# A change to a kernel

A Trainium2 kernel in Tile. Each change is traced through the code before it is run; then its result is given, and at the end why.

## The inputs

From the reference program:

~~~python
kernel_name = 'mk_seq_preln_d4_jaxref_r8_f404c4'
~~~

The reference program's inputs, by name, type and shape:

~~~text
L0_attn_x: float32 [8, 512, 128]
L0_attn_Wq: float32 [128, 128]
L0_attn_gq: float32 [128]
L0_attn_bq: float32 [128]
L0_attn_Wk: float32 [128, 128]
L0_attn_gk: float32 [128]
L0_attn_bk: float32 [128]
L0_attn_Wv: float32 [128, 128]
L0_attn_gv: float32 [128]
L0_attn_bv: float32 [128]
L0_attn_Wp: float32 [128, 128]
L0_attn_bp: float32 [128]
L0_ffn_Wm: float32 [128, 128]
L0_ffn_bm: float32 [128]
L0_ffn_expert_emb: float32 [16, 16]
L0_ffn_W1: float32 [16, 16, 64]
L0_ffn_b1: float32 [16, 64]
L0_ffn_W2: float32 [16, 64, 16]
L0_ffn_b2: float32 [16, 16]
L0_ffn_Wo: float32 [128, 128]
L0_ffn_bo: float32 [128]
L1_attn_w_qkv: float32 [384, 128]
L1_attn_w_out: float32 [128, 128]
L1_ffn_index_b: int32 [256]
L1_ffn_index_t: int32 [256]
L1_ffn_sw1: float32 [64, 128]
L1_ffn_sb1: float32 [64]
L1_ffn_sw2: float32 [64, 128]
L1_ffn_sb2: float32 [64]
L1_ffn_sw3: float32 [128, 64]
L1_ffn_sb3: float32 [128]
L1_ffn_s_ln_g: float32 [64]
L1_ffn_s_ln_b: float32 [64]
L1_ffn_sg_w: float32 [1, 128]
L1_ffn_sg_b: float32 [1]
L1_ffn_eg_w: float32 [8, 128]
L1_ffn_eg_b: float32 [8]
L1_ffn_exp_bias: float32 [8]
L1_ffn_ew1: float32 [8, 64, 128]
L1_ffn_eb1: float32 [8, 64]
L1_ffn_ew2: float32 [8, 64, 128]
L1_ffn_eb2: float32 [8, 64]
L1_ffn_ew3: float32 [8, 128, 64]
L1_ffn_eb3: float32 [8, 128]
L1_ffn_sel_ln_g: float32 [64]
L1_ffn_sel_ln_b: float32 [64]
L2_attn_q_w: float32 [16, 64, 128]
L2_attn_q_b: float32 [16, 1, 64]
L2_attn_k_w: float32 [16, 64, 128]
L2_attn_k_b: float32 [16, 1, 64]
L2_attn_v_w: float32 [16, 64, 128]
L2_attn_v_b: float32 [16, 1, 64]
L2_attn_l_w: float32 [128, 1024]
L2_attn_l_b: float32 [1, 128]
L2_ffn_expert_weights: float32 [1024, 2]
L2_ffn_expert_indices: int32 [1024, 2]
L2_ffn_w1_A: float32 [512, 128]
L2_ffn_w1_B: float32 [512, 512]
L2_ffn_w2_A: float32 [512, 512]
L2_ffn_w2_B: float32 [512, 128]
L3_attn_W1: float32 [128, 128]
L3_attn_W2: float32 [128, 128]
L3_attn_bias: float32 [128]
L3_attn_embeddings_table: float32 [21, 128]
L3_ffn_w_gate: float32 [352, 128]
L3_ffn_w_up: float32 [352, 128]
L3_ffn_w_down: float32 [128, 352]
~~~

## The kernel

This version passes the check below. Parts that the changes do not touch are left out, as marked.

~~~python
from types import SimpleNamespace
from contextlib import ExitStack, contextmanager
import numpy as np
import concourse.bacc as bacc
import concourse.bass as bass
import concourse.tile as tile
from concourse import mybir
from concourse.bass_utils import run_bass_kernel_spmd
F32 = mybir.dt.float32
I32 = mybir.dt.int32
U32 = mybir.dt.uint32
AF = mybir.ActivationFunctionType
ALU = mybir.AluOpType
AX = mybir.AxisListType
SYNC = mybir.DependencyInfo(mybir.DependencyClass.Sync, mybir.DependencyReason.DATA)
P = 128
D = 128
NB = 8
TB = 512
J = TB // P
# ... lines 21 to 24 left out
    ident = np.eye(P)
# ... lines 26 to 42 left out
def _layout(w):
# ... lines 44 to 86 left out
    blobs["f2"] = {
# ... lines 88 to 90 left out
        "w2b": _rows(w["L2_ffn_w2_B"]),
    }
    pad3 = np.zeros((32, D), np.float32)
    blobs["l3"] = {
        "w1": w["L3_attn_W1"],
# ... lines 96 to 102 stand in the diff
        "down": w["L3_ffn_w_down"],
    }
    blobs["rows"] = {
        "gates": np.concatenate([w["L1_ffn_eg_b"], w["L1_ffn_sg_b"]])[None, :],
        "eb1": w["L1_ffn_eb1"].reshape(1, 512),
# ... lines 108 to 122 left out
    arrays, spans = {}, {}
    for blob, parts in blobs.items():
        at, spans[blob] = 0, {}
# ... lines 126 to 128 left out
        arrays[blob] = np.ascontiguousarray(np.concatenate(list(parts.values()), 1))
    return arrays, spans
def body(ctx, tc, dram, spans, x_in, ib, it, ic, ei, out):
    nc = tc.nc
    const = ctx.enter_context(tc.tile_pool(name="const", bufs=1))
    resid = ctx.enter_context(tc.tile_pool(name="resid", bufs=1))
    stat = ctx.enter_context(tc.tile_pool(name="stat", bufs=3))
    norm = ctx.enter_context(tc.tile_pool(name="norm", bufs=2))
    banks = {}
    @contextmanager
    def psum(tags):
        with tc.tile_pool(
            name="psum", bufs=1, space=bass.MemoryType.PSUM, reuse_waits="tile"
# ... lines 142 to 144 left out
    def bank2():
        return banks["pool"].tile([P, 2, TB], F32, tag="two", name="ps2", bufs=banks["tags"]["two"])
    def bank3():
        return banks["pool"].tile([P, 3, TB], F32, tag="three", name="ps3", bufs=banks["tags"]["three"])
    def bank(tag="one"):
        if tag == "one" and "own" in banks:
            return banks["own"]
        return banks["pool"].tile([P, TB], F32, tag=tag, name="ps1", bufs=banks["tags"][tag])
    early = ExitStack()
    first = early.enter_context(tc.tile_pool(name="first", bufs=1))
    def load(blob, engine, pool=const):
        rows, cols = dram[blob].shape
        t = pool.tile([rows, cols], F32, tag=f"blob_{blob}", name=f"blob_{blob}")
        engine.dma_start(t, dram[blob])
        return {k: t[:, lo:hi] for k, (lo, hi) in spans[blob].items()}
# ... lines 160 to 165 left out
    rows = load("rows", nc.scalar, first)
# ... lines 167 to 174 left out
    for k, src in enumerate((ib, it)):
# ... lines 176 to 180 left out
    f2, a2 = {}, {}
    ident = c["ident"]
    ones = const.tile([1, P], F32, tag="ones", name="ones")
# ... lines 184 to 196 left out
    def mm(out_, lhs, rhs, start=True, stop=True):
        nc.tensor.matmul(out_, lhs, rhs, start=start, stop=stop)
    def by_token(terms, bias, width=D, tiles=J, by=None):
        ps = bank()
# ... lines 201 to 216 left out
    def add_to_residual(b, pv):
        nc.vector.tensor_tensor(x[b], x[b], pv, ALU.add)
    def cols(t, j):
        return t[:, j * P : (j + 1) * P]
    def layer0():
        with ExitStack() as st:
            once = st.enter_context(tc.tile_pool(name="f0c", bufs=1))
# ... lines 224 to 266 left out
            def stats(b):
                l0[b]["by"] = stats_of(x[b], J)
            def scale(b):
                l0[b]["xn"] = xn = norm.tile([P, J, D], F32, tag="xn", name="xn")
                nb, rs = l0[b]["by"]
                scaled(xn, x[b], (nb, rs), 3)
                r1, n1 = rs[:, 3:4], nb[:, 3:4]
                nc.gpsimd.tensor_scalar(xn[:, 3, :], x[b][:, 3, :], r1, n1, ALU.mult, ALU.add)
# ... lines 275 to 281 left out
                    nc.tensor.transpose(cols(ps, j), l0[b]["xn"][:, j, :], ident)
                l0[b]["xt"] = norm.tile([P, TB], F32, tag="xt", name="xt")
# ... lines 284 to 390 left out
            with (
                tc.tile_pool(name="a0h", bufs=1) as hp,
                tc.tile_pool(name="a0", bufs=2) as ap,
# ... lines 394 to 450 left out
                hm = wp.tile([P, 4, TB], F32, tag="hm", name="hm", bufs=3)
# ... lines 452 to 544 left out
                def fetch(done):
                    k = len(gs)
                    if k < 4 * NB and k // 4 in written and (k < 3 or 4 * (k - 2) <= done):
                        gs[k] = spread(k // 4, k % 4)
# ... lines 549 to 581 left out
    rest = first.tile([P, NT], F32, tag="rest", name="rest")
    at_col = const.tile([P, 2], F32, tag="at_col", name="at_col")
# ... lines 584 to 589 stand in the diff
        s6 = stat.tile([P, J, 6], F32, tag="s6", name="s6")
        mv = stat.tile([P, J, 2], F32, tag="mv", name="mv")
# ... lines 592 to 601 left out
    def scaled(dst, src, by, n, j0=0):
# ... lines 603 to 612 left out
    def stats(b):
        t[b]["by"] = stats_of(x[b], J)
    def scale(b, part=(0, J)):
        if part[0] == 0:
            t[b]["xn"] = norm.tile([P, J, D], F32, tag="xn", name="xn")
        scaled(t[b]["xn"], x[b], t[b]["by"], part[1], part[0])
    def turned(pool, tag, src, bufs=2):
        ps = bank()
        for j in range(J):
            nc.tensor.transpose(cols(ps, j), src[:, j, :], ident)
        dst = pool.tile([P, TB], F32, tag=tag, name=tag, bufs=bufs)
# ... lines 624 to 643 left out
        t[0]["xn"] = xn = norm.tile([P, J, D], F32, tag="xn", name="xn")
# ... lines 645 to 652 left out
        ps = bank()
        for j in range(J):
            nc.tensor.transpose(cols(ps, j), xn[:, j, :], ident)
        t[0]["xt"] = norm.tile([P, TB], F32, tag="xt", name="xt", bufs=2)
        nc.vector.tensor_copy(t[0]["xt"], ps)
        yield "V"
    def put_rows(b, pool, engine, tag=None):
        put = pool.tile([P, 4 if tag else 2, TB], F32, tag=tag or "put", name="put")
# ... lines 661 to 666 left out
        ps = bank()
        for _ in range(n):
# ... lines 669 to 677 left out
    def layer1():
        with tc.tile_pool(name="l1", bufs=2) as wp, tc.tile_pool(name="l1c", bufs=1) as once:
# ... lines 680 to 684 left out
                ex = wp.tile(shape, F32, tag=f"ex{tag}", name="ex")
# ... lines 686 to 838 left out
                    c_["row", m] = row = once.tile([P, D], F32, tag=f"row{m}", name="row")
# ... lines 840 to 846 left out
                    nc.tensor.transpose(cols(ps, m), c_["row", m], ident)
# ... lines 848 to 874 left out
                c_["one"] = one = once.tile(wide, F32, tag="one", name="one")
# ... lines 876 to 883 left out
                    at = wp.tile([P, 8], U32, tag="at", name="at")
# ... lines 885 to 1018 left out
            with tc.manual_schedule():
# ... lines 1020 to 1028 left out
                for k, name in enumerate(("eb1", "eb2")):
                    lo, hi = spans["rows"][name]
                    nc.sync.dma_start(ebs[:, k, :], dram["rows"][:, lo:hi].partition_broadcast(P))
                nought = once.tile([P, J, D], F32, tag="nought", name="nought")
                nc.gpsimd.memset(nought, 0.0)
                for b in range(1, NB):
# ... lines 1035 to 1040 stand in the diff
                            f(i + lag)
                gather(7)
# ... lines 1043 to 1112 left out
                xn = norm.tile([P, J, D], F32, tag="xn", name="xn")
# ... lines 1114 to 1122 left out
    I3 = 352
# ... lines 1124 to 1126 left out
    def fp4_scale(pool, src, blocks, bufs=1, room=None):
        shape = [P, blocks, 16]
# ... lines 1129 to 1132 left out
        a = pool.tile([P, room, 16], F32, tag=f"fa{room}", name="fa", bufs=bufs)[:, :blocks, :]
        nc.vector.tensor_reduce(sc, s3, AX.X, ALU.max, apply_absolute_value=True)
# ... lines 1135 to 1140 left out
    def fp4_round(pool, dst, sc, a, blocks, room=None):
        shape = [P, blocks, 16]
        room = room or blocks
        m = pool.tile([P, room, 16], F32, tag=f"fm{room}", name="fm")[:, :blocks, :]
# ... lines 1145 to 1149 left out
        nc.vector.tensor_tensor(a, a, m, ALU.subtract)
        nc.gpsimd.tensor_tensor(
            dst.rearrange("p (n k) -> p n k", k=16),
            a,
            sc.unsqueeze(2).to_broadcast(shape),
# ... lines 1155 to 1161 stand in the diff
            qb = wp.tile([P, 8], F32, tag="qb", name="qb", bufs=1)
            xts, vs_, qks, exs, outs, cts = {}, {}, {}, {}, {}, {}
            steps = {}
            def at(frame, hook, *fs):
                steps.setdefault((frame, hook), []).extend(fs)
# ... lines 1167 to 1169 left out
            def norm_steps(b, dst, bias=None, part=(0, J)):
                t = {}
                tiles = range(*part)
                js = slice(*part)
                def stats():
                    s6 = stat.tile([P, J, 6], F32, tag="s6", name="s6")
                    t["mv"] = mv = stat.tile([P, J, 2], F32, tag="mv", name="mv")
                    t["rs"] = rs = stat.tile([P, J], F32, tag="rs", name="rs")
                    for j in tiles:
                        nc.vector.bn_stats(s6[:, j, :], x[b][:, j, :])
                    for j in tiles:
                        nc.vector.bn_aggr(mv[:, j, :], s6[:, j, :])
                    t["nb"] = nb = stat.tile([P, J], F32, tag="nb", name="nb")
                    nc.vector.tensor_scalar(nb[:, js], mv[:, js, 0], -1.0, None, ALU.mult)
                    rstd_(rs[:, js], mv[:, js, 1])
                    nc.gpsimd.tensor_tensor(nb[:, js], nb[:, js], rs[:, js], ALU.mult)
                def scale():
                    rs, nb = t["rs"], t["nb"]
                    t["xn"] = xn = norm.tile([P, J, D], F32, tag="xn", name="xn")
# ... lines 1189 to 1206 left out
                        nc.tensor.transpose(cols(ps, j), t["xn"][:, j, :], ident)
# ... lines 1208 to 1210 left out
                def make():
                    xts[b] = wp.tile([P, TB], F32, tag="xt", name="xt")
                    return xts[b]
# ... lines 1214 to 1246 left out
            def mark(ins):
                m = nc.sync.nop(nofuse=True).ins
                tc.add_manual_dep(m, ins.name, SYNC)
                return m
            low, high = slice(0, 64), slice(64, P)
            def in_halves(first, second):
                def a():
                    m = mark(first()[-1])
                    def b():
                        tc.add_manual_dep(second()[0], m.name, SYNC)
                    return b
                return a
            def project(n):
# ... lines 1260 to 1269 left out
                def put(*args, **kw):
                    ins = nc.tensor.matmul(*args, **kw).ins
                    if after:
                        tc.add_manual_dep(ins, after.pop().name, SYNC)
                    return ins
# ... lines 1275 to 1311 left out
            def scores(n, half, between=lambda: None, more=()):
# ... lines 1313 to 1339 left out
                for kt in tiles:
                    ps, nm = made[kt]
                    ex[kt] = wp.tile([P, 2, TB], F32, tag="ex", name="ex", bufs=7)
# ... lines 1343 to 1352 left out
            def weigh(n, half):
                ex, sm, vs = exs[n]
                tiles = slice(2 * half, 2 * half + 2)
                nc.vector.reciprocal(sm[:, tiles, :], sm[:, tiles, :])
                nc.gpsimd.tensor_tensor(
                    vs[:, tiles, :, :],
                    vs_[n][:, tiles, :].rearrange("p j (i n) -> p j i n", i=2),
# ... lines 1360 to 1369 stand in the diff
                            vs[:, kt, i, :],
                            ex[kt][:, i, :],
                            start=(kt == 0),
                            stop=(kt == J - 1),
                        )
                ct = wp.tile([P, TB], F32, tag="ct", name="ct")
                nc.scalar.copy(ct, ps)
                return ct
            def output(n, ct):
                b, cc = divmod(n, 8)
                if cc == 0:
                    outs[b] = bank("o")
                for j in range(J):
                    mm(
                        cols(outs[b], j),
                        cols(ct, j),
                        cols(a2["l"], cc),
                        start=(cc == 0 and j == 0),
                        stop=(cc == 7 and j == J - 1),
                    )
                if cc == 7 and n < N - 1:
# ... lines 1391 to 1464 stand in the diff
            def tap_weights():
                w = lp.tile([P, 4, TB], F32, tag="cg", name="tapw")
                more = lp.tile([P, TB], F32, tag="tapx", name="tapx")
                for k, i in enumerate(turned_taps):
                    part = w[:, k // 4, :] if k < 16 else more
# ... lines 1470 to 1485 left out
            def layer3(b, xp, tile_, part=(0, J), conv_bank="one", h_tag="h"):
# ... lines 1487 to 1496 left out
                def conv_v(*taps):
                    acc = tile_("acc", block("acc", 2))[:, lo:hi]
                    for i in taps:
                        src, w = tap(i)
                        if "acc" in t:
                            nc.vector.scalar_tensor_tensor(acc, src, w, acc, ALU.mult, ALU.add)
                        else:
                            nc.vector.tensor_scalar(acc, src, w, None, ALU.mult)
                        t["acc"] = acc
# ... lines 1506 to 1569 left out
                    t["xt"] = xt = tile_("xt", block("xt3", 2))[:, lo:hi]
# ... lines 1571 to 1605 left out
                def pair(i):
                    h = tile_("h", h_tile)
                    return h[:, 2 * i : 2 * i + 2, :].rearrange("p j i -> p (j i)")
                def quant_h1(i):
                    t["fh", i] = fp4_scale(lp, pair(i), 44)
                def quant_h2(i):
                    fp4_round(lp, pair(i), *t["fh", i], 44)
# ... lines 1613 to 1617 left out
                def turn_h(i):
                    h = tile_("h", h_tile)
                    ht = tile_("ht", lambda: lp.tile([P, J, 3, P], F32, tag="ht", name="ht"))
                    for j in (2 * i, 2 * i + 1):
                        pt = bank()
                        for k, at_ in thirds:
                            nc.tensor.transpose(
                                pt[:C3, k * P : (k + 1) * P], h[:, j, at_ : at_ + C3], ident
                            )
                        nc.scalar.copy(
                            ht[:C3, j, :, :], pt[:C3, : 3 * P].rearrange("p (i n) -> p i n", i=3)
                        )
                def down():
                    ht = tile_("ht", None)
                    po = bank()
                    for j in range(j0, j1):
                        for k, _ in thirds:
                            mm(
                                cols(po, j),
                                ht[:C3, j, k, :],
                                wt["down"][:C3, k, :],
                                start=(j == j0 and k == 0),
                                stop=(j == j1 - 1 and k == 2),
                            )
                    added(po)
                    stored()
# ... lines 1644 to 1648 left out
                def gate_steps(j):
# ... lines 1650 to 1663 left out
                    def second():
                        pg, pu = t["gate", j]
                        return rows_(pu, "up", low, False) + rows_(pg, "gate", high, False)
                    return in_halves(first, second)
                stats, scale, turn_, _ = norm_steps(
                    b, lambda: xp()[:, pad + lo : pad + hi], "b3", part
                )
                stats2, scale2, _, t2 = norm_steps(b, None, None, part)
# ... lines 1672 to 1684 stand in the diff
                    (3, "G", lambda: s.conv_s(11, 12)),
# ... lines 1686 to 1712 stand in the diff
                return s
            for b in range(1, NB):
                stats, scale, turn_, _ = norm_steps(b, new_xt(b), "lb")
                n = max(8 * b - 10, 3)
# ... lines 1717 to 1734 stand in the diff
            at(24, "G", lambda: weights.extend(tap_weights()))
            for k in range(len(turned_taps)):
                at(25 + k, "G", lambda: weights.pop(0)())
# ... lines 1738 to 1806 left out
            def weights_in_frames():
                raw, wq, g_ = {}, {}, {}
                def load_raw():
                    wide = lp.tile([P, 4, TB], F32, tag="cg", name="l3w")
# ... lines 1811 to 1821 left out
                def turned_w(name):
                    ps = bank()
                    w_ = wq[name]
                    if name == "down":
# ... lines 1826 to 1829 left out
                        wt["down"] = const.tile([P, 3, P], F32, tag="wd", name="wd")
# ... lines 1831 to 1834 left out
                    else:
                        for i, w in chunks:
                            nc.tensor.transpose(
                                ps[:, i * P : i * P + w], cols(w_, i)[:w], ident[:w, :w]
# ... lines 1839 to 1880 stand in the diff
                    made["rows"] = lp.tile([P, TB], F32, tag="acc", name="rows", bufs=2)
                    nc.sync.dma_start(
                        made["rows"].rearrange("p (j d) -> p j d", j=J),
                        back[b * TB : (b + 1) * TB, :].rearrange("(j p) d -> p j d", p=P),
                    )
                def add():
                    rows_ = made["rows"].rearrange("p (j d) -> p j d", j=J)
                    nc.gpsimd.tensor_tensor(x[b], x[b], rows_, ALU.add)
# ... lines 1889 to 1894 left out
            with tc.manual_schedule():
# ... lines 1896 to 1898 left out
                for n in range(N):
                    scores(
                        n,
                        0,
# ... lines 1903 to 1909 stand in the diff
                        ct = context(n - 1)
                    weigh(n, 0)
                    hook(n, "G")
# ... lines 1913 to 1917 left out
                    else:
                        hook(n, "D")
                        queries(n + 2)
                        if n > 0:
                            output(n - 1, ct)
# ... lines 1923 to 1932 stand in the diff
    with tc.manual_schedule():
        layer0()
        later = ctx.enter_context(tc.tile_pool(name="later", bufs=1, side="right"))
        f2.update(load("f2", nc.sync, later))
# ... lines 1937 to 1942 left out
def build(inputs):
    w = {k: np.asarray(v) for k, v in inputs.items()}
    arrays, spans = _joined(_layout(w))
    arrays["x"] = np.ascontiguousarray(w["L0_attn_x"].reshape(NT * P, D))
    arrays["ib"] = np.ascontiguousarray(w["L1_ffn_index_b"].reshape(1, 256))
    arrays["it"] = np.ascontiguousarray(w["L1_ffn_index_t"].reshape(1, 256))
    by_row = np.stack([w["L1_ffn_index_b"], w["L1_ffn_index_t"]]).reshape(2, 2, P)
    arrays["ic"] = np.ascontiguousarray(by_row.transpose(2, 0, 1))
# ... lines 1951 to 1956 stand in the diff
        for k, a in arrays.items()
    }
    out = nc.dram_tensor("out", (NT * P, D), F32, kind="ExternalOutput").ap()
# ... lines 1960 to 1962 left out
def kernel(**inputs):
    nc, arrays = build(inputs)
    r = run_bass_kernel_spmd(nc, [arrays], core_ids=[0])
    return r.results[0]["out"].reshape(NB, TB, D)
~~~

## The check

Each version is built for the chip and then run in the instruction-level simulator with its race detector on. The run must end, and the outputs must be finite and agree with the reference within bounds. A version can fail by a data race, a semaphore race, a deadlock, NaN or inf, wrong values, a read of memory that it has not written, or a refusal by the build. The simulator fills memory that was never written with NaN and refuses most reads of bytes that still belong to an earlier tile. Tile gives a tile its slot at its first write; tiles of one tag take their slots in the order in which the code first writes them, while other ready work may be reordered; a deadlock over slots is found when the kernel is built. The race detector takes semaphore waits and drains, with what follows from them, as order. Queue order serves between TensorE's matmuls and transposes, except in the row-tile case below; on another engine it does not order a compute instruction's write after an earlier compute instruction's read, whatever the distance. It also counts as data races, when nothing orders them, two engines on one PSUM bank and 32-partition quadrant, reads included; two matmuls from different row tiles of one tiling mode into one bank and quadrant; and two Pool instructions in which different Q7 cores both read or both write the same 16 partitions, the cores being counted from each operand's start partition. A wait on an engine's compute instruction covers its earlier compute instructions. Most reads of SBUF or PSUM bytes last written under another tensor's name are refused, padding included.

## Change 1, to the kernel above

~~~diff
--- before.py
+++ after.py
@@ -96,7 +96,10 @@
         "w2": w["L3_attn_W2"],
         "taps": w["L3_attn_embeddings_table"].T,
     }
+    tri = np.triu(np.ones((P, P), np.float32), 1)
     blobs["l3w"] = {
+        "tri": tri,
+        "every": np.ones((P, P), np.float32),
         "ew": w["L2_ffn_expert_weights"].reshape(8, P, 2).transpose(1, 0, 2).reshape(P, 16),
         "gate": _rows(np.concatenate([w["L3_ffn_w_gate"], pad3], 0)),
         "up": _rows(np.concatenate([w["L3_ffn_w_up"], pad3], 0)),
@@ -584,6 +587,9 @@
     at_int = first.tile([P, 2], U32, tag="at_int", name="at_int")
     by_rows = tc.dram_tile([NT * P, D], F32, name="by_rows")
     back = tc.dram_tile([NT * P, D], F32, name="back")
+    slots_in = [tc.dram_tile([16 * P, D], F32, name=f"slots_in{b}") for b in range(2)]
+    slots_out = [tc.dram_tile([15 * P, D], F32, name=f"slots_out{b}") for b in range(2)]
+    blank = {}
     inv = const.tile([P, NT], F32, tag="inv", name="inv")
     val = const.tile([P, 2, D], F32, tag="val", name="val")
     def stats_of(src, n):
@@ -1035,6 +1041,14 @@
                     nc.sync.dma_start(
                         back[b * TB : (b + 1) * TB, :].rearrange("(j p) d -> p j d", p=P), nought
                     )
+                for b in range(2):
+                    blank[b] = [
+                        nc.sync.dma_start(
+                            slots_in[b][k * TB : (k + 1) * TB, :].rearrange("(j p) d -> p j d", p=P),
+                            nought,
+                        ).ins
+                        for k in range(4)
+                    ]
                 for i in range(NB):
                     for f, lag in stages:
                         if 0 <= i + lag < NB and (f, i) != (turn_, 0):
@@ -1155,7 +1169,6 @@
             ALU.mult,
         )
     wt = {}
-    gates2 = tc.dram_tile([8, 2, TB], F32, name="gates2")
     def late():
         with tc.tile_pool(name="a2", bufs=2) as wp, tc.tile_pool(name="l3", bufs=1) as lp:
             N = NB * 8
@@ -1360,10 +1373,12 @@
                     sm[:, tiles, :].unsqueeze(3).to_broadcast([P, 2, 2, 64]),
                     ALU.mult,
                 )
-            def context(n):
+            def context(n, between=lambda: None):
                 ex, sm, vs = exs.pop(n)
                 ps = bank("c")
                 for kt in range(J):
+                    if kt == 2:
+                        between()
                     for i in range(2):
                         mm(
                             ps[64 * i : 64 * (i + 1), :],
@@ -1391,74 +1406,227 @@
                     add_to_residual(b, outs[b].rearrange("p (j d) -> p j d", j=J))
             w1b = f2["w1b"].rearrange("p (c f) -> p c f", c=4)
             w2a = f2["w2a"].rearrange("p (f e) -> p f e", f=4)
-            ges = {}
-            def fetch(b):
-                ges[b] = lp.tile([P, 4, TB], F32, tag="ge", name="ge")
-                for i in range(2):
-                    nc.sync.dma_start(
-                        ges[b][64 * i : 64 * (i + 1), :, :],
-                        gates2.rearrange("(c i) b t -> i b c t", i=2)[i, b]
-                        .unsqueeze(0)
-                        .to_broadcast([64, 4, TB]),
-                    )
-            def experts(b, xt, meanwhile):
-                cg = lp.tile([P, 4, TB], F32, tag="cg", name="cg")
-                hms, pcs = {}, {}
-                def low(cc):
-                    pa = bank()
-                    mm(pa, cols(f2["w1a"], cc), xt)
-                    a = lp.tile([P, TB], F32, tag="lowa", name="lowa", bufs=2)
-                    nc.vector.tensor_copy(a, pa)
-                    return a
-                def up(cc, a, fs):
-                    for f in fs:
-                        hms[cc, f] = wp.tile([P, 2, TB], F32, tag="ex", name="hm", bufs=7)
+            spots = lp.tile([P, 16], U32, tag="spots", name="spots")
+            share = lp.tile([P, 16], F32, tag="share", name="share")
+            owner = lp.tile([P, 16], I32, tag="owner", name="owner")
+            n_slots = 15
+            def both(name):
+                return lp.tile([P, 4, TB], F32, tag=name, name=name).rearrange("p a t -> p (a t)")
+            class Rows:
+                def __init__(self, b):
+                    self.b = b
+                    self.norm = norm_steps(b, None)
+                def stats(self):
+                    self.norm[0]()
+                def scale(self):
+                    self.norm[1]()
+                def put(self, js):
+                    b, xn = self.b, self.norm[3]["xn"]
+                    self.puts = puts = getattr(self, "puts", [])
+                    for j in js:
+                        for k in range(2):
+                            at_ = 8 * b + 2 * j + k
+                            if puts:
+                                nc.gpsimd.nop(nofuse=True)
+                            ins = nc.gpsimd.indirect_dma_start(
+                                slots_in[b],
+                                bass.IndirectOffsetOnAxis(spots[:, at_ : at_ + 1], 0),
+                                xn[:, j, :],
+                                None,
+                            ).ins
+                            for other in puts:
+                                tc.declare_no_dep(ins, other, reason="no two rows have one slot")
+                            for other in blank[b]:
+                                tc.add_manual_dep(ins, other.name, SYNC)
+                            puts.append(ins)
+                def load(self):
+                    self.slots = both("ge")
+                    ins = nc.sync.dma_start(
+                        self.slots[:, : n_slots * D].rearrange("p (g d) -> p g d", d=D),
+                        slots_in[self.b][: n_slots * P, :].rearrange("(g p) d -> p g d", p=P),
+                    ).ins
+                    for other in self.puts:
+                        tc.add_manual_dep(ins, other.name, SYNC)
+                def more_weights(self):
+                    fa = lp.tile([P, 44, 16], F32, tag="fa44", name="oa").rearrange("p n k -> p (n k)")
+                    fm = lp.tile([P, 44, 16], F32, tag="fm44", name="or").rearrange("p n k -> p (n k)")
+                    ht = lp.tile([P, J, 3, P], F32, tag="ht", name="ow").rearrange(
+                        "p j k n -> p (j k n)"
+                    )
+                    h = lp.tile([P, J, I3], F32, tag="h", name="ow").rearrange("p j i -> p (j i)")
+                    s0, s1 = (lp.tile([P, I3], F32, tag="s", name="ow", bufs=2) for _ in range(2))
+                    tapx = lp.tile([P, TB], F32, tag="tapx", name="ow")
+                    rows_ = [fa, ht, h, s0]
+                    ranks = [(fm[:, :512], fm[:, 512:640])]
+                    ranks += [(t_[:, 640:1152], t_[:, 1152:1280]) for t_ in (ht, h)]
+                    ranks += [(tapx, s1[:, :P])]
+                    self.extra = {}
+                    for q in range(7):
+                        i, m = divmod(q, 2)
+                        r = slice(64 * m, 64 * (m + 1))
+                        e = nc.values_load(
+                            owner[:1, 7 * self.b + q : 7 * self.b + q + 1],
+                            engines=(mybir.EngineType.SP,),
+                            min_val=0,
+                            max_val=7,
+                            skip_runtime_bounds_check_because="the minimum with 7 of a count",
+                        )
+                        row = rows_[i][:, 320 * m : 320 * (m + 1)]
+                        nc.sync.dma_start(row, dram["byrow"][bass.ds(e * P, P), :])
+                        if i < 3:
+                            src = (fm, ht, h)[i]
+                            lo = 640 if i else 0
+                            nc.sync.dma_start(
+                                src[r, lo : lo + 640], dram["byrank"][bass.ds(e * 64, 64), :]
+                            )
+                        else:
+                            for dst, lo, hi in ((ranks[3][0], 0, 512), (ranks[3][1], 512, 640)):
+                                nc.sync.dma_start(
+                                    dst[r, :], dram["byrank"][bass.ds(e * 64, 64), lo:hi]
+                                )
+                        self.extra[8 + q] = row, ranks[i]
+                def w1a(self, g):
+                    if g < 8:
+                        return f2["w1a"][:, 64 * g : 64 * (g + 1)]
+                    return self.extra[g][0][:, :64]
+                def w2a(self, g, f):
+                    if g < 8:
+                        return f2["w2a"][:, 512 * f + 64 * g : 512 * f + 64 * (g + 1)]
+                    return self.extra[g][0][:, 64 * (f + 1) : 64 * (f + 2)]
+                def w1b(self, g, f):
+                    r = (low, high)[g % 2]
+                    if g < 8:
+                        at_ = 512 * (g // 2) + P * f
+                        return f2["w1b"][r, at_ : at_ + P]
+                    return self.extra[g][1][0][r, P * f : P * (f + 1)]
+                def w2b(self, g):
+                    r = (low, high)[g % 2]
+                    if g < 8:
+                        return cols(f2["w2b"], g // 2)[r, :]
+                    return self.extra[g][1][1][r, :]
+                def products(self, meanwhile):
+                    S = self.slots.rearrange("p (g d) -> p g d", d=D)
+                    xt = both("cg")
+                    hms = {}
+                    def pair(i):
+                        return [g for g in (2 * i, 2 * i + 1) if g < n_slots]
+                    def at_(i):
+                        return slice((i % 4) * P, (i % 4 + 1) * P)
+                    def halved(dst, src, whole):
+                        if whole:
+                            nc.vector.tensor_copy(dst, src)
+                        else:
+                            nc.vector.tensor_copy(dst[:, : 3 * P], src[:, : 3 * P])
+                            nc.vector.tensor_copy(dst[:64, 3 * P :], src[:64, 3 * P :])
+                    def turned_(k):
+                        two = bank2().rearrange("p a t -> p (a t)")
+                        n = min(8, n_slots - 8 * k)
+                        for g in range(n):
+                            nc.tensor.transpose(cols(two, g), S[:, 8 * k + g, :], ident)
+                        dst = xt[:, 8 * k * P : (8 * k + n) * P]
+                        (nc.vector.tensor_copy if k else nc.scalar.copy)(dst, two[:, : n * P])
+                    def lows(k):
+                        ps = bank()
+                        for i in range(4 * k, 4 * k + 4):
+                            for g in pair(i):
+                                r = (low, high)[g % 2]
+                                mm(ps[r, at_(i)], self.w1a(g), cols(xt, g))
+                        a = lp.tile([P, TB], F32, tag="lowa", name="lowa", bufs=2)
+                        halved(a, ps, k == 0)
+                        return a
+                    def up(i):
                         p1 = bank2()
-                        for i in range(2):
-                            r = slice(64 * i, 64 * (i + 1))
-                            mm(p1[:, i, :], w1b[r, cc, f * P : (f + 1) * P], a[r, :])
-                        nc.scalar.activation(hms[cc, f], p1, AF.Gelu)
-                def down(cc, fs):
-                    if fs[0] == 0:
-                        pcs[cc] = bank("c")
-                    for f in fs:
-                        for i in range(2):
-                            e = 2 * cc + i
-                            mm(
-                                pcs[cc][64 * i : 64 * (i + 1), :],
-                                w2a[:, f, e * 64 : (e + 1) * 64],
-                                hms[cc, f][:, i, :],
-                                start=(f == 0),
-                                stop=(f == 3),
+                        for f in range(4):
+                            for g in pair(i):
+                                r = (low, high)[g % 2]
+                                mm(p1[:, g % 2, at_(f)], self.w1b(g, f), la[i // 4][r, at_(i)])
+                        hms[i] = hm = wp.tile([P, 2, TB], F32, tag="ex", name="hm", bufs=7)
+                        n = len(pair(i))
+                        nc.scalar.activation(hm[:, :n, :], p1[:, :n, :], AF.Gelu)
+                    def down(i):
+                        if i % 4 == 0:
+                            self.down = bank()
+                        for f in range(4):
+                            for g in pair(i):
+                                r = (low, high)[g % 2]
+                                mm(
+                                    self.down[r, at_(i)],
+                                    self.w2a(g, f),
+                                    hms[i][:, g % 2, at_(f)],
+                                    start=(f == 0),
+                                    stop=(f == 3),
+                                )
+                        if i % 4 == 3:
+                            d = norm.tile([P, TB], F32, tag="xt", name="down")
+                            halved(d, self.down, i < 4)
+                            return d
+                    def last(k, d):
+                        two = [bank(), bank("c")]
+                        for i in range(4 * k, 4 * k + 4):
+                            for g in pair(i):
+                                r = (low, high)[g % 2]
+                                mm(two[g % 2][:, at_(i)], d[r, at_(i)], self.w2b(g))
+                        n = min(8, n_slots - 8 * k)
+                        dst = S[:, 8 * k : 8 * (k + 1), :].rearrange("p (i m) d -> p i m d", m=2)
+                        for m, f in enumerate((nc.scalar.copy, nc.vector.tensor_copy)):
+                            w_ = (n + 1 - m) // 2
+                            f(dst[:, :w_, m, :], two[m][:, : w_ * P].rearrange("p (i d) -> p i d", d=D))
+                        nc.sync.dma_start(
+                            slots_out[self.b][8 * k * P : (8 * k + n) * P, :].rearrange(
+                                "(g p) d -> p g d", p=P
+                            ),
+                            S[:, 8 * k : 8 * k + n, :],
+                        )
+                    la = []
+                    turned_(0)
+                    turned_(1)
+                    meanwhile(lambda: la.append(lows(0)))
+                    la.append(lows(1))
+                    up(0)
+                    up(1)
+                    down(0)
+                    up(2)
+                    up(3)
+                    down(1)
+                    down(2)
+                    up(4)
+                    up(5)
+                    d0 = down(3)
+                    down(4)
+                    up(6)
+                    up(7)
+                    last(0, d0)
+                    down(5)
+                    down(6)
+                    d1 = down(7)
+                    return lambda: last(1, d1)
+                def back(self, js):
+                    if js[0] == 0:
+                        self.rows = both("cg").rearrange("p (n d) -> p n d", d=D)
+                    for j in js:
+                        for k in range(2):
+                            n = 2 * j + k
+                            at_ = 8 * self.b + n
+                            nc.gpsimd.indirect_dma_start(
+                                self.rows[:, n, :],
+                                None,
+                                slots_out[self.b],
+                                bass.IndirectOffsetOnAxis(spots[:, at_ : at_ + 1], 0),
                             )
-                    if fs[-1] == 3:
-                        nc.vector.tensor_tensor(cg[:, cc, :], pcs[cc], ges[b][:, cc, :], ALU.mult)
-                a = low(0)
-                for cc in range(5):
-                    nxt = low(cc + 1) if cc < 3 else None
-                    for fs in ((0, 1), (2, 3)):
-                        if cc < 4:
-                            up(cc, a, fs)
-                        if cc == 0 and fs[0] == 0:
-                            meanwhile()
-                        if cc > 0:
-                            down(cc - 1, fs)
-                    a = nxt
-                if b == 0:
-                    fetch(1)
-                def last():
-                    ps = bank("c")
+                def add(self):
+                    xb = x[self.b]
                     for j in range(J):
-                        for i in range(4):
-                            mm(
-                                cols(ps, j),
-                                cols(cg[:, i, :], j),
-                                cols(f2["w2b"], i),
-                                start=(j == 0 and i == 0),
-                                stop=(j == J - 1 and i == 3),
+                        for k in range(2):
+                            n = 2 * j + k
+                            at_ = 8 * self.b + n
+                            nc.vector.scalar_tensor_tensor(
+                                xb[:, j, :],
+                                self.rows[:, n, :],
+                                share[:, at_ : at_ + 1],
+                                xb[:, j, :],
+                                ALU.mult,
+                                ALU.add,
                             )
-                    add_to_residual(b, ps.rearrange("p (j d) -> p j d", j=J))
-                return last
             pad = 20
             turned_taps = tuple(range(1, 21))
             tap_w = {}
@@ -1672,13 +1840,15 @@
                 return SimpleNamespace(t=t, **{k: v for k, v in locals().items() if callable(v)})
             def planned(b, f0_):
                 s = layer3(b, *shared3(b))
-                soon = b < 2 or b == NB - 2
-                z = 9 - soon
+                early = b == NB - 2
+                wide = b < NB - 3
+                z = 10 if wide else 8 if early else 9
                 plan = [
-                    (1, "V", s.stats) if b < 2 else (0, "E", s.stats),
+                    (0, "E", s.stats),
                     (1, "G", s.scale),
                     (1, "E", s.turn_),
-                    (2, "V", lambda: s.conv_v(1, 2, 3, 4)),
+                    (2, "V", lambda: s.conv_v(1, 2)),
+                    (3, "V", lambda: s.conv_v(3, 4)),
                     (2, "G", lambda: s.conv_s(6, 7)),
                     (2, "E", lambda: s.conv_s(8, 9, 10)),
                     (2, "D", lambda: s.conv_v(5)),
@@ -1686,27 +1856,28 @@
                     (3, "E", lambda: s.conv_s(13, 14, 15)),
                     (4, "G", lambda: s.conv_s(16, 17)),
                     (4, "E", lambda: s.conv_s(18, 19, 20)),
-                    (5, "V", s.join),
+                    (5, "D", s.join),
                     (5, "E", s.conv_out),
                     (5, "E", s.stats2),
                     (6, "G", s.scale2),
-                    (6, "E", s.quant_x1) if soon else (7, "V", s.quant_x1),
+                    (6, "E", s.quant_x1) if early else (z - 2, "V", s.quant_x1),
                     (z - 1, "V", s.quant_x2),
                     (z - 1, "E", s.turn_x),
                 ]
                 for j in range(J):
-                    g = z + j + int(b > 0 and j > 0)
+                    g = z + j + int(not wide and j > 0)
                     plan.append((g, "S", s.gate_steps(j)))
                     plan.append((g, "P", lambda j=j: s.gate_out(j, *s.t["gate", j])))
                     plan.append((g, "V", lambda j=j: s.gated_v(j)))
+                h_ = z + int(not wide)
                 plan += [
-                    (z + 2, "V", lambda: s.quant_h1(0)),
-                    (z + 3, "V", lambda: s.quant_h2(0)),
-                    (z + 4, "V", lambda: s.quant_h1(1)),
-                    (z + 5, "V", lambda: s.quant_h2(1)),
-                    (z + 5, "P", lambda: s.turn_h(0)),
-                    (z + 6, "P", lambda: s.turn_h(1)),
-                    (z + 6, "E", s.down) if b > NB - 4 else (z + 7, "P", s.down),
+                    (h_ + 1, "V", lambda: s.quant_h1(0)),
+                    (h_ + 2, "V", lambda: s.quant_h2(0)),
+                    (h_ + 3, "V", lambda: s.quant_h1(1)),
+                    (h_ + 4, "V", lambda: s.quant_h2(1)),
+                    (h_ + 4, "P", lambda: s.turn_h(0)),
+                    (h_ + 5, "P", lambda: s.turn_h(1)),
+                    (z + 6, "E", s.down) if b > NB - 5 else (z + 6, "P", s.down),
                 ]
                 for frame, kind, f in plan:
                     at(f0_ + frame, kind, f)
@@ -1717,18 +1888,19 @@
                 at(n, "V", stats)
                 at(n + 1, "G", scale)
                 at(n + 1, "E", turn_)
-            start = [8 * b + (9 if b < 2 else 8) for b in range(NB)]
-            experts_after = {}
+            start = [12, 20, 27, 34, 41, 48, 56]
+            rows_after = {}
             for b in range(2):
-                made = {}
-                def make(made=made):
-                    made["xt"] = lp.tile([P, TB], F32, tag="xt3", name="xt3", bufs=2)
-                    return made["xt"]
-                stats, scale, turn_, _ = norm_steps(b, make)
-                at(8 * b + 9, "V", stats)
-                at(8 * b + 9, "G", scale)
-                at(8 * b + 9, "E", turn_)
-                experts_after[8 * b + 9] = (b, made)
+                rows_after[8 * b + 10] = r_ = Rows(b)
+                at(8 * b + 8, "E", r_.stats)
+                at(8 * b + 8, "E", r_.more_weights)
+                at(8 * b + 9, "V", r_.scale)
+                at(8 * b + 9, "G", lambda r_=r_: r_.put((0, 1)))
+                at(8 * b + 9, "E", lambda r_=r_: r_.put((2, 3)))
+                at(8 * b + 10, "V", r_.load)
+                at(8 * b + 11, "G", lambda r_=r_: r_.back((0, 1)))
+                at(8 * b + 11, "E", lambda r_=r_: r_.back((2, 3)))
+                at(8 * b + 12, "V", r_.add)
             for b in range(NB - 1):
                 last = planned(b, start[b])
             weights = []
@@ -1839,42 +2011,101 @@
                             )
                         wt[name] = const.tile([P, I3], F32, tag="wt_" + name, name="wt_" + name)
                         nc.vector.tensor_copy(wt[name], ps[:, :I3])
-                def gates_by_token():
-                    s_ = lp.tile([P, I3], F32, tag="s", name="gk", bufs=2)
-                    ef, gk, gate = s_[:, :16], s_[:, 16:144], s_[:, 144:208]
+                def tokens_experts():
+                    w_ = lp.tile([P, TB], F32, tag="prod", name="places", bufs=3)
+                    m_ = lp.tile([P, TB], F32, tag="prod", name="places", bufs=3)
+                    g_.update(w=w_, m=m_)
+                    ef = m_[:, :16]
                     nc.vector.tensor_copy(ef, exp_i.rearrange("p t k -> p (t k)"))
+                    nc.vector.tensor_copy(share, raw["ew"])
                     shape = [P, 16, 8]
-                    g3 = gk.rearrange("p (n e) -> p n e", e=8)
                     nc.vector.tensor_tensor(
-                        g3,
+                        w_[:, :P].rearrange("p (n e) -> p n e", e=8),
                         c["iota8"].unsqueeze(1).to_broadcast(shape),
                         ef.unsqueeze(2).to_broadcast(shape),
                         ALU.is_equal,
                     )
+                def counted():
+                    w_ = g_["w"]
+                    ps = bank()
+                    mm(ps[:, :P], raw["tri"], w_[:, :P])
+                    mm(ps[:, P : 2 * P], raw["every"], w_[:, :P])
+                    nc.vector.tensor_copy(w_[:, P : 3 * P], ps[:, : 2 * P])
+                def ranks():
+                    w_, m_ = g_["w"], g_["m"]
+                    one, before, tot, up_to = (cols(w_, i) for i in range(4))
+                    by_column = up_to.rearrange("p (b c e) -> p b c e", b=2, e=8)
+                    t4 = tot.rearrange("p (b c e) -> p b c e", b=2, e=8)
+                    nc.vector.tensor_copy(by_column[:, :, 0, :], t4[:, :, 0, :])
+                    for i in range(1, 8):
+                        nc.vector.tensor_tensor(
+                            by_column[:, :, i, :], by_column[:, :, i - 1, :], t4[:, :, i, :], ALU.add
+                        )
+                    nc.vector.tensor_tensor(before, before, up_to, ALU.add)
+                    nc.vector.tensor_tensor(before, before, tot, ALU.subtract)
+                    nc.vector.tensor_tensor(before, before, one, ALU.mult)
+                    nc.vector.tensor_reduce(
+                        m_[:, 16:32], before.rearrange("p (n e) -> p n e", e=8), AX.X, ALU.add
+                    )
+                    more, ends = m_[:, 32:48], m_[:, 48:64]
+                    n_ = m_[:, 64:80]
+                    nc.vector.tensor_copy(
+                        n_.rearrange("p (b e) -> p b e", e=8), by_column[:, :, 7, :]
+                    )
+                    nc.vector.tensor_scalar(more, n_, float(P), None, ALU.is_gt)
+                    for i in range(2, 8):
+                        nc.vector.scalar_tensor_tensor(
+                            more, n_, float(i * P), more, ALU.is_gt, ALU.add
+                        )
+                    nc.vector.tensor_copy(ends, more)
+                    e3 = ends.rearrange("p (b e) -> p b e", e=8)
+                    for i in range(1, 8):
+                        nc.vector.tensor_tensor(
+                            e3[:, :, i : i + 1], e3[:, :, i - 1 : i], e3[:, :, i : i + 1], ALU.add
+                        )
+                    nc.vector.tensor_tensor(more, ends, more, ALU.subtract)
+                def slots():
+                    w_, m_ = g_["w"], g_["m"]
+                    one, tmp = cols(w_, 0), cols(w_, 1)
+                    ef, rank_, begins, ends = (m_[:, 16 * i : 16 * (i + 1)] for i in range(4))
+                    far, to = m_[:, 80:96], m_[:, 96:112]
+                    shape = [P, 2, 8, 8]
                     nc.vector.tensor_tensor(
-                        g3, g3, raw["ew"].unsqueeze(2).to_broadcast(shape), ALU.mult
-                    )
-                    g4 = gk.rearrange("p (t k e) -> p t k e", k=2, e=8)
+                        tmp.rearrange("p (b c e) -> p b c e", b=2, e=8),
+                        one.rearrange("p (b c e) -> p b c e", b=2, e=8),
+                        begins.rearrange("p (b e) -> p b e", e=8).unsqueeze(2).to_broadcast(shape),
+                        ALU.mult,
+                    )
+                    nc.vector.tensor_reduce(
+                        far, tmp.rearrange("p (n e) -> p n e", e=8), AX.X, ALU.add
+                    )
+                    nc.vector.tensor_tensor(far, far, ef, ALU.subtract)
+                    nc.vector.tensor_scalar(far, far, float(P), float(7 * P), ALU.mult, ALU.add)
+                    nc.vector.scalar_tensor_tensor(far, rank_, float(P), far, ALU.is_ge, ALU.mult)
+                    nc.vector.scalar_tensor_tensor(to, ef, float(P), rank_, ALU.mult, ALU.add)
+                    nc.vector.tensor_tensor(to, to, far, ALU.add)
+                    nc.vector.tensor_copy(spots, to)
+                    shape = [P, 2, 7, 8]
+                    q = tmp[:, :112].rearrange("p (b g e) -> p b g e", b=2, e=8)
                     nc.vector.tensor_tensor(
-                        gate.rearrange("p (t e) -> p t e", e=8), g4[:, :, 0, :], g4[:, :, 1, :], ALU.add
-                    )
-                    g_["gate"] = gate
-                def gates_out():
-                    pg = bank()
-                    nc.tensor.transpose(pg[:64, :P], g_["gate"], ident)
-                    gt = norm.tile([P, J, D], F32, tag="xn", name="gt")[:64, 0, :]
-                    nc.vector.tensor_copy(gt, pg[:64, :P])
-                    for t in range(8):
-                        nc.sync.dma_start(
-                            gates2[:, t // J, (t % J) * P : (t % J + 1) * P], gt[8 * t : 8 * (t + 1), :]
-                        )
+                        q,
+                        ends.rearrange("p (b e) -> p b e", e=8).unsqueeze(2).to_broadcast(shape),
+                        c["iota8"][:, :7].unsqueeze(1).unsqueeze(3).to_broadcast(shape),
+                        ALU.is_le,
+                    )
+                    nc.vector.tensor_reduce(
+                        to[:, :14].rearrange("p (b g) -> p b g", b=2), q, AX.X, ALU.add
+                    )
+                    nc.vector.tensor_scalar(to[:, :14], to[:, :14], 7.0, None, ALU.min)
+                    nc.vector.tensor_copy(owner[:, :14], to[:, :14])
                 at(0, "V", load_raw)
                 for frame, name in ((1, "gate"), (2, "up"), (4, "down")):
                     at(frame, "V", lambda name=name: rounded(name))
                     at(frame + 1, "E", lambda name=name: turned_w(name))
-                at(5, "V", gates_by_token)
-                at(6, "E", gates_out)
-                at(7, "G", lambda: fetch(0))
+                at(5, "V", tokens_experts)
+                at(6, "E", counted)
+                at(7, "V", ranks)
+                at(8, "V", slots)
             def rows_in(b):
                 made = {}
                 def fetch_rows():
@@ -1903,7 +2134,7 @@
                         lambda: (n > 0 or (values(0), queries(1)), hook(n, "P")),
                         steps.pop((n, "S"), ()),
                     )
-                    if n - 1 in experts_after:
+                    if n - 1 in rows_after:
                         waiting()
                     hook(n, "V")
                     if n - 1 in exs:
@@ -1923,10 +2154,11 @@
                         values(n + 1)
                     weigh(n, 1)
                     hook(n, "E")
-                    if n in experts_after:
-                        eb, made = experts_after[n]
+                    if n in rows_after:
                         kept = []
-                        waiting = experts(eb, made["xt"], lambda: kept.append(context(n)))
+                        waiting = rows_after[n].products(
+                            lambda between: kept.append(context(n, between))
+                        )
                         ct = kept[0]
                 end()
             assert not steps, steps
@@ -1951,6 +2183,16 @@
     arrays["ei"] = np.ascontiguousarray(
         w["L2_ffn_expert_indices"].reshape(8, P, 2).transpose(1, 0, 2)
     )
+    w1a, w1b, w2a, w2b = (
+        w[f"L2_ffn_{k}"].reshape(8, 64, -1) for k in ("w1_A", "w1_B", "w2_A", "w2_B")
+    )
+    arrays["byrank"] = np.ascontiguousarray(np.concatenate([w1b, w2b], 2).reshape(8 * 64, 640))
+    arrays["byrow"] = np.ascontiguousarray(
+        np.concatenate(
+            [w1a.transpose(0, 2, 1), w2a.reshape(8, 64, 4, P).transpose(0, 3, 2, 1).reshape(8, P, 256)],
+            2,
+        ).reshape(8 * P, 320)
+    )
     nc = bacc.Bacc("TRN2", target_bir_lowering=False, num_devices=1)
     dram = {
         k: nc.dram_tensor(f"in_{k}", a.shape, mybir.dt.from_np(a.dtype), kind="ExternalInput").ap()
~~~

### Trace

1. Hunks in order.
- Layout: `tri` and `every` (128 columns each) join blob `l3w`.
- DRAM tiles `slots_in` [2048,128] and `slots_out` [1920,128], two each; dict `blank`.
- Layer 1: eight more DMAs from `nought` into `slots_in`.
- `gates2` is removed; `context` gets `between`.
- `experts` becomes class `Rows`: tags ge, cg, fa44, fm44, ht, h, s, tapx, lowa, ex, norm xt, PSUM one/two/c; new tiles spots, share, owner.
- `planned`: frames move, starts are 12, 20, 27, 34, 41, 48, 56.
- The gates become counts, ranks and slots; the frame loop calls `products`; `byrank` and `byrow` become inputs.

2. Counting. `mm(ps[:, :P], raw["tri"], w_[:, :P])` gives out[m] = sum over k of tri[k,m]·one[k]. triu with offset 1 keeps k<m, so it is a strict prefix within a column. `every` gives column totals. Both matmuls default to start and stop and take disjoint columns; clearing bits leaves the data alone. `by_column` is the inclusive sum over 8 columns; `before + up_to - tot` is the number of earlier rows of that expert. Times `one`, summed over e, it is the rank.

3. Extra slots. `more` is (n>128)+(n>256)+…+(n>896), which is ceil(n/128)-1 for n>0. The total is 1024 per half: one expert with all gives 7 extras, and a split never gives more, so `n_slots = 15` holds. `ends` is the inclusive sum and `more = ends - more` the begin. `slots` unpacks m_ at 0, 16, 32, 48 as ef, rank, begins, ends, matching the writes. For rank ≥ 128: 128e + rank + 128(7+begin-e) = 896+128·begin+rank; rank 128 with begin 0 gives 1024, slot 8 row 0. The maximum is 1919, inside both tensors.

4. Owner. `ends <= g` counted over e gives the expert whose range holds g; unused g counts 8 and `min` with 7 caps it. `ds(e*P, P)` ends at most at 1024 and `ds(e*64, 64)` at 512. The write is at hook 8 V, the `values_load` at 8 E and 16 E. `to[:, :14]` is overwritten only after `spots` is copied.

5. Could the scatter race? Rows are unique across the eight puts of a half, as (expert, rank) is unique. `declare_no_dep` drops put-put edges, which could also hide the zero fills behind the last writer; `tc.add_manual_dep(ins, other.name, SYNC)` over `blank[b]` restores them for every put. `load` adds an edge to each of the eight puts. The fills cover 4×512 = 2048 rows, so empty slots read zero, not NaN. The gather reads `slots_out` after `last(0)` in frame 10 and `last(1)` in `waiting()`, which precedes hook 11 G; rows 0..1023 and 1024..1919 are all written. The Trainium skill (DMA page) requires unique indices and completion waits between dependent DMAs; both are present.

6. Extra weights. fa holds columns 0:640 of 704; fm 0:640; ht (1536) and h (1408) hold rows at 0:640 and ranks at 640:1280; q=6 has s0[:, :320], tapx and s1[:, :128], partitions 0:64. For q=3: i=1, m=1, row ht[:, 320:640], rank ht[64:128, 640:1280], g=11 odd so it reads `high`. It agrees. `byrow` has 64+256 columns and w2a takes 64(f+1). The layout of w1_A in f2 is in left-out lines.

7. Tag lifetimes. more_weights at frame 8 comes after turned_w("down") at 5. For b=1 at 16, the last use is `waiting()` in frame 19. Layer 3 of block 0 starts at 12: quant_x1 at 20 V, gates at 22, quant_h1 at 23; tap_weights at 24. Nothing falls in 16..19. cg: raw until 6, xt at 10, rows 11 to 12, again 18 to 20, tapw at 24. ge: 10 to 11, then 18. l3w in cg grows by 256 columns; the printed widths suggest about 1400 of 2048, though `load_raw` is left out.

8. PSUM in `products`. `up`: the stationary operand has K=64 at r, so even g uses row tile 0 and bank 0 of p1, odd g row tile 64 and bank 1. `last`: `two[g % 2]` likewise splits bank() and bank("c"). So no two row tiles meet in one bank, which is the PSUM page's warning about row tiles. `lows` and `down` have K=128 and differ by column half. In `down`, start at f==0 clears bits in its own quadrants only; low and high groups are in different quadrants, and successive i are closed groups. No conflict.

9. Odd slot 15. pair(7)=[14]. turned_(1) copies 896 columns; `halved(…, False)` reads [:, :384] and [:64, 384:512]; gelu takes one plane; last(1) copies w_=4 and 3. No unwritten byte is read, in PSUM or in S.

10. hm tiles: after context(n) has consumed its four ex, live hms are 0,1; 1,2,3; 3,4,5; 5,6,7; below 7. Banks: `down(4)` opens a "one" while `last(0)` takes another, so "one" needs two; the bank counts are left out, but gate_steps keeps pu and pg together. "c" is evacuated by `nc.scalar.copy(ct, ps)` before last(0) takes it. `d0`, `d1` fit norm xt with two.

11. Residual order. output(7) runs in frame 8 before hook E, where `r_.stats` reads x[0]; add at 12 V precedes layer 3 stats at 12 E. b=1: 16, 20, 20. Block 5: output(47) in frame 48, stats 48 E. Block 6: 56 likewise.

12. Plan. Wide, block 0: gates 22..25; quant_h1(0) at 23 V follows gated_v(1) in the list; quant_h1(1) 25 V after gated_v(3); turn_h(1) 27 P; down 28 P. Block 1 reaches quant_x1 at 28 V, after quant_h2(1) at 26 V. Blocks 4 and 5: both at 55 V, block 4 appended first. Block 5: turn_h(1) 63 P, down 63 E. Block 6 keeps its old offsets except the split conv_v and join at 61 D. conv_v sums are merely reordered.

13. Operand legality. The three-free-dimension broadcasts on Vector have SBUF inputs; no Pool instruction touches PSUM; copies to U32/I32 are of exact small integers. In `context`, `between` puts lows(0) into another bank in mid-group, harmless to "c".

14. Weighing. No fault is found in the printed lines. The riskiest access is the eight unordered scatters into `slots_in`, closed by unique slots and the manual edges to `blank[b]` and from `puts` to the load. What remains is left-out bank counts, acc timing in `rows_in`, and space. The forecast is a pass.

Verdict before the run: it passes the check (chance of passing: 75 in 100).

### Result

The version passed the check. It also gave the right result on a Trainium2 chip.

## Why change 1 passed

A near version deadlocked:

~~~text
DeadlockException: Deadlock detected!
Tile ps1_14032 (needed by I-14033, InstMatmult from kernel.py::201) is waiting for a slot of tag 'one' of pool 'psum' (bufs=2); all of that tag's slots are held by ps1_14012, ps1_14013.
If the tiles on a line above must be live at the same time, raise bufs= for their tag or give some of them another tag.
  line 2204, in kernel: nc, arrays = build(inputs)
  line 2200, in build: with tile.TileContext(nc) as tc, ExitStack() as ctx:
~~~

From that version to this one:

~~~diff
--- before.py
+++ after.py
@@ -589,5 +589,5 @@
     back = tc.dram_tile([NT * P, D], F32, name="back")
     slots_in = [tc.dram_tile([16 * P, D], F32, name=f"slots_in{b}") for b in range(2)]
-    slots_out = [tc.dram_tile([16 * P, D], F32, name=f"slots_out{b}") for b in range(2)]
+    slots_out = [tc.dram_tile([15 * P, D], F32, name=f"slots_out{b}") for b in range(2)]
     blank = {}
     inv = const.tile([P, NT], F32, tag="inv", name="inv")
@@ -1427,4 +1427,6 @@
                         for k in range(2):
                             at_ = 8 * b + 2 * j + k
+                            if puts:
+                                nc.gpsimd.nop(nofuse=True)
                             ins = nc.gpsimd.indirect_dma_start(
                                 slots_in[b],
@@ -1876,5 +1878,5 @@
                     (h_ + 4, "P", lambda: s.turn_h(0)),
                     (h_ + 5, "P", lambda: s.turn_h(1)),
-                    (z + 6, "E", s.down) if b > NB - 4 else (z + 6, "P", s.down),
+                    (z + 6, "E", s.down) if b > NB - 5 else (z + 6, "P", s.down),
                 ]
                 for frame, kind, f in plan:
~~~

The easiest place to break was block 4's `s.down` against block 5's first gate. Block 4 is `wide`, so `z = 10`, and `start[4]` is 41: `z + 6` is frame 57. Block 5 has `z = 9` and starts at 48, so `gate_steps(0)` and `gate_out(0)` also fall in frame 57. The gate's `pg, pu = t["gate", j]` are held from the "S" steps until `gated_v` in "V".

In the near version `b > NB - 4` is false for block 4, so `down` was in (57, "P"). It was appended before block 5's `gate_out`, because `planned` runs in block order. Its `po = bank()` needed a third tile of tag `one`. The message gives `bufs=2`, both slots held, and a waiting matmul. The code then issues the releasing `gated_v` only behind `down`. That the holders are block 5's gate banks is likely; the message names only tiles. `b > NB - 5` moves block 4 to (57, "E"), after "V" has freed both.

Wide blocks 0 to 3 run `down` at 28, 36, 43 and 50, before the next block's first gates at 30, 37, 44 and 51. In the earlier passing kernel block 4's `down` was at frame 56, one before block 5's gates at 57. The rule comes from the message and code order: a tag with two slots cannot give a third before a release.

The trace in hindsight. The forecast was right. The deciding comparison is missing, though: step 10 notes that pu and pg are kept together, and step 12 lists some frames for blocks 0, 1, 4, 5 and 6, but neither places block 4's `down` (frame 57) against block 5's first gate (57).

The message settles the count that step 10 left open: tag `one` has two slots, which `down(4)` beside `last(0)` just fits. The pass settles the space and `rows_in` timing doubts of step 14. Step 6 left the layout of w1_A to unseen lines, and step 7's width of `l3w` was an estimate; both rested on left-out code.

To carry over. When a change moves pipeline frames, compute for each block, above all where the offset formula changes between neighbours, which steps share a frame and hook. Then follow the append order, counting the PSUM tiles of each tag still held when the next is first written.
